# Vector-engine construction of the turned one-hot tiles in the scores-and-messages pass, now with an accumulator output

A Trainium2 kernel in raw Bass, reviewed for correctness before it was run.

## The reference

~~~python
import numpy as np
import jax
import jax.numpy as jnp
def _softmax(x, axis=-1):
    return jax.nn.softmax(x, axis=axis)
def _gelu(x):
    return jax.nn.gelu(x, approximate=True)
def _silu(x):
    return jax.nn.silu(x)
def _sigmoid(x):
    return jax.nn.sigmoid(x)
def _layernorm(x, axis=-1, eps=1e-05):
    m = jnp.mean(x, axis=axis, keepdims=True)
    v = jnp.var(x, axis=axis, keepdims=True)
    return (x - m) / jnp.sqrt(v + eps)
def _scatter_add(tgt, idx, src, axis=0):
    return tgt.at[idx].add(src)
def _segment_sum(src, seg, n):
    return jax.ops.segment_sum(src, seg, n)
kernel_name = 'mk_gnn_resnorm_d2_gnn_r8_275127'
def setup_inputs(seed: int=0):
    np.random.seed(seed)
    _w = jnp.asarray
    def _rec_inputs():
        import jax
        import jax.numpy as jnp
        _gk = jax.random.key(seed)
        x = -0.0005121 + 1.001 * jax.random.normal(jax.random.fold_in(_gk, 1), (12500, 32), jnp.float32)
        src = jax.random.randint(jax.random.fold_in(_gk, 2), (200000,), 0, 12500, jnp.int32)
        dst = jnp.minimum((12500 * jax.random.uniform(jax.random.fold_in(_gk, 3), (200000,)) ** 2.0).astype(jnp.int32), 99999)
        _o = jnp.argsort(dst, stable=True)
        src = src[_o]
        dst = dst[_o]
        edge_attr3_2x32 = -8.16379e-05 + 0.999858 * jax.random.normal(jax.random.fold_in(_gk, 12), (200000, 2, 32), jnp.float32)
        return (x, src, dst, edge_attr3_2x32)
    x, src, dst, edge_attr3_2x32 = _rec_inputs()
    def _L0_gnn_setup():
        import jax, jax.numpy as jnp
        import numpy as np
        N_NODES = 12500
        N_EDGES = 200000
        D_IN, D_HID, D_OUT = (32, 64, 32)
        def sage_conv(x, edge_index, W_l, b_l, W_r, num_segments):
            src, dst = (edge_index[0], edge_index[1])
            agg = jax.ops.segment_sum(x[src], dst, num_segments=num_segments)
            return agg @ W_l.T + b_l + x @ W_r.T
        key = jax.random.key(seed)
        ks = jax.random.split(key, 8)
        x = jax.random.normal(ks[0], (N_NODES, D_IN), dtype=jnp.float32)
        edge_index = jax.random.randint(ks[1], (2, N_EDGES), 0, N_NODES, dtype=jnp.int64)
        s_in = 1.0 / np.sqrt(D_IN)
        s_hid = 1.0 / np.sqrt(D_HID)
        W_l_in = jax.random.normal(ks[2], (D_HID, D_IN), dtype=jnp.float32) * s_in
        b_l_in = jnp.zeros((D_HID,), dtype=jnp.float32)
        W_r_in = jax.random.normal(ks[3], (D_HID, D_IN), dtype=jnp.float32) * s_in
        W_l_out = jax.random.normal(ks[4], (D_OUT, D_HID), dtype=jnp.float32) * s_hid
        b_l_out = jnp.zeros((D_OUT,), dtype=jnp.float32)
        W_r_out = jax.random.normal(ks[5], (D_OUT, D_HID), dtype=jnp.float32) * s_hid
        return {'x': x, 'edge_index': edge_index, 'W_l_in': W_l_in, 'b_l_in': b_l_in, 'W_r_in': W_r_in, 'W_l_out': W_l_out, 'b_l_out': b_l_out, 'W_r_out': W_r_out}
    _L0_gnn_all = _L0_gnn_setup()
    _L0_gnn_in = {k: v for k, v in _L0_gnn_all.items() if k in ('W_l_in', 'b_l_in', 'W_r_in', 'W_l_out', 'b_l_out', 'W_r_out')}
    del _L0_gnn_all
    def _L1_gnn_setup():
        import jax, jax.numpy as jnp
        import numpy as np
        N = 6250
        E = 200000
        H = 2
        F = 32
        IN = 32
        OUT = 32
        NEG_SLOPE = 0.2
        key = jax.random.key(seed)
        ks = jax.random.split(key, 11)
        s = 0.1
        return {'feat': jax.random.normal(ks[0], (N, IN), jnp.float32), 'r_feat': jax.random.normal(ks[1], (E, H, F), jnp.float32), 'src': jax.random.randint(ks[2], (E,), 0, N), 'dst': jax.random.randint(ks[3], (E,), 0, N), 'W1': jax.random.normal(ks[4], (IN, OUT), jnp.float32) * s, 'b1': jnp.zeros((OUT,), jnp.float32), 'W2s': jax.random.normal(ks[5], (IN, H * F), jnp.float32) * s, 'b2s': jnp.zeros((H * F,), jnp.float32), 'W2d': jax.random.normal(ks[6], (IN, H * F), jnp.float32) * s, 'b2d': jnp.zeros((H * F,), jnp.float32), 'attn': jax.random.normal(ks[7], (1, H, F), jnp.float32) * s}
    _L1_gnn_all = _L1_gnn_setup()
    _L1_gnn_in = {k: v for k, v in _L1_gnn_all.items() if k in ('W1', 'b1', 'W2s', 'b2s', 'W2d', 'b2d', 'attn')}
    del _L1_gnn_all
    return {'x': x, 'src': src, 'dst': dst, 'edge_attr3_2x32': edge_attr3_2x32, 'L0_gnn_W_l_in': _L0_gnn_in['W_l_in'], 'L0_gnn_b_l_in': _L0_gnn_in['b_l_in'], 'L0_gnn_W_r_in': _L0_gnn_in['W_r_in'], 'L0_gnn_W_l_out': _L0_gnn_in['W_l_out'], 'L0_gnn_b_l_out': _L0_gnn_in['b_l_out'], 'L0_gnn_W_r_out': _L0_gnn_in['W_r_out'], 'L1_gnn_W1': _L1_gnn_in['W1'], 'L1_gnn_b1': _L1_gnn_in['b1'], 'L1_gnn_W2s': _L1_gnn_in['W2s'], 'L1_gnn_b2s': _L1_gnn_in['b2s'], 'L1_gnn_W2d': _L1_gnn_in['W2d'], 'L1_gnn_b2d': _L1_gnn_in['b2d'], 'L1_gnn_attn': _L1_gnn_in['attn']}
def reference(x, src, dst, edge_attr3_2x32, L0_gnn_W_l_in, L0_gnn_b_l_in, L0_gnn_W_r_in, L0_gnn_W_l_out, L0_gnn_b_l_out, L0_gnn_W_r_out, L1_gnn_W1, L1_gnn_b1, L1_gnn_W2s, L1_gnn_b2s, L1_gnn_W2d, L1_gnn_b2d, L1_gnn_attn):
    import jax
    import jax.numpy as jnp
    def _L0_gnn_ref(x, edge_index, W_l_in, b_l_in, W_r_in, W_l_out, b_l_out, W_r_out):
        import jax, jax.numpy as jnp
        import numpy as np
        N_NODES = 12500
        N_EDGES = 200000
        D_IN, D_HID, D_OUT = (32, 64, 32)
        def sage_conv(x, edge_index, W_l, b_l, W_r, num_segments):
            src, dst = (edge_index[0], edge_index[1])
            agg = jax.ops.segment_sum(x[src], dst, num_segments=num_segments)
            return agg @ W_l.T + b_l + x @ W_r.T
        n = x.shape[0]
        h = sage_conv(x, edge_index, W_l_in, b_l_in, W_r_in, n)
        h = jax.nn.relu(h)
        out = sage_conv(h, edge_index, W_l_out, b_l_out, W_r_out, n)
        return out
    def _L1_gnn_ref(feat, r_feat, src, dst, W1, b1, W2s, b2s, W2d, b2d, attn):
        import jax, jax.numpy as jnp
        import numpy as np
        N = 6250
        E = 200000
        H = 2
        F = 32
        IN = 32
        OUT = 32
        NEG_SLOPE = 0.2
        n = feat.shape[0]
        feat_src = (feat @ W2s + b2s).reshape(n, H, F)
        feat_dst = (feat @ W2d + b2d).reshape(n, H, F)
        en = feat_src[src]
        ev = feat_dst[dst]
        e = jax.nn.leaky_relu(en + ev, negative_slope=NEG_SLOPE)
        e = jnp.sum(e * attn, axis=-1, keepdims=True)
        m = jax.ops.segment_max(e, dst, num_segments=n)
        m = jnp.where(jnp.isfinite(m), m, 0.0)
        ee = jnp.exp(e - m[dst])
        denom = jax.ops.segment_sum(ee, dst, num_segments=n)
        alpha = ee / jnp.maximum(denom[dst], 1e-09)
        msg = jax.nn.softmax(en * r_feat * alpha, axis=-1)
        g_agg = jax.ops.segment_sum(msg, dst, num_segments=n)
        g_sum = jnp.sum(g_agg, axis=1)
        rst = (feat + g_sum) @ W1 + b1
        return rst
    edge_index = jnp.stack([src, dst])
    x = _layernorm(x + _L0_gnn_ref(x, edge_index, L0_gnn_W_l_in, L0_gnn_b_l_in, L0_gnn_W_r_in, L0_gnn_W_l_out, L0_gnn_b_l_out, L0_gnn_W_r_out), axis=-1)
    x = _layernorm(x + _L1_gnn_ref(x, edge_attr3_2x32, src, dst, L1_gnn_W1, L1_gnn_b1, L1_gnn_W2s, L1_gnn_b2s, L1_gnn_W2d, L1_gnn_b2d, L1_gnn_attn), axis=-1)
    return x
_drawn_inputs = setup_inputs
def setup_inputs(seed=0):
    import zlib
    import numpy as np
    out = dict(_drawn_inputs(seed))
    spreads = {'L0_gnn_b_l_in': (0.0, 0.296),
     'L0_gnn_b_l_out': (0.0, 0.8),
     'L1_gnn_b1': (0.0, 0.1),
     'L1_gnn_b2s': (0.0, 0.8),
     'L1_gnn_b2d': (0.0, 0.8)}
    factors = {'edge_attr3_2x32': 8.0, 'L1_gnn_W2s': 8.0, 'L1_gnn_W2d': 8.0, 'L1_gnn_attn': 8.0}
    for name, (base, spread) in spreads.items():
        noise = np.random.default_rng([zlib.crc32(name.encode()), seed]).standard_normal(out[name].shape)
        drawn = base * np.exp(spread * noise) if base else spread * noise
        out[name] = jnp.asarray(drawn.astype(out[name].dtype))
    for name, factor in factors.items():
        out[name] = (out[name] * factor).astype(out[name].dtype)
    return out
~~~

## The kernel before

This version passed the check below.

Parts that the change does not touch are left out, as marked.

~~~python
import concourse.bass as bass
from concourse import mybir
from concourse.alu_op_type import AluOpType as ALU
from contextlib import ExitStack
F32 = mybir.dt.float32
I32 = mybir.dt.int32
BF16 = mybir.dt.bfloat16
F16 = mybir.dt.float16
ACT = mybir.ActivationFunctionType
AX = mybir.AxisListType
DVE_ENGINE = [mybir.EngineType.DVE]
SP_ENGINE = [mybir.EngineType.SP]
P = 128
HEAD = 4
K = 4
GROUP = P * K
WINDOW = 128
SLOTS = 4
SG = 2
ST = SG * K
IG = SLOTS * SG
F = 32
HID = 64
H = 2
ROW = HID + H
PART = 3
BEFORE = 3
SROWS = 32
HALF = GROUP // 2
APIECE = 2 * SROWS
BIG = 1.0e38
EPS = 1e-5
SLOPE = 0.2
SCRATCH = 16432
CLAMPED = "set-up clamps the starts"
NOWHERE = 1 << 20
CLASSES = ((2, 64, 64), (4, 160, 32), (6, 160, 20), (8, 144, 16), (10, 156, 12), (12, 120, 10), (14, 180, 9),
           (16, 112, 8), (18, 56, 7))
FIRST_TILES = 1032
STORED = 48
PAIR = 65536.0
UNPAIR = float(1 << 24)
HEAD_TILES = sum(tiles for _, tiles, _ in CLASSES)
WIDEST = max(span for span, _, _ in CLASSES) // 2
assert all(span % 2 == 0 for span, _, _ in CLASSES)
CELLS = 1000
ALL_HIGHS = 100
BANK = 512
RING = 4
LEAD = 2
LOWS = 4
QUARTERS = 4
SHARES = 2 * QUARTERS
# ... lines 54 to 190 left out
def build(nc, x, src, dst, edge_attr, wl_in, bl_in, wr_in, wl_out, bl_out, wr_out,
          w1, b1, w2s, b2s, w2d, b2d, attn, out):
    N, E = x.shape[0], src.shape[0]
    IT, G, J, NCH = sizes(N, E)
    LONG = K * GROUP
    NK = NCH * K
    assert NK == ALL_HIGHS
    FULLJ, RESTJ = E // LONG, E % LONG
    assert J <= P and RESTJ % K == 0 and N % K == 0
    y_dram = nc.dram_tensor("y_scratch", (NCH * GROUP, F), F32, kind="Internal").ap()
    x_dram = nc.dram_tensor("x_parts", (NCH * GROUP, 3 * F), BF16, kind="Internal").ap()
    ys_dram = nc.dram_tensor("y_parts", (NCH * GROUP, 3 * F), BF16, kind="Internal").ap()
    fs_dram = nc.dram_tensor("fs_scratch", (NCH * GROUP, ROW), F32, kind="Internal").ap()
    fd_dram = nc.dram_tensor("fd_scratch", (NCH * GROUP, ROW), F32, kind="Internal").ap()
    dst_dram = nc.dram_tensor("dst_scratch", ((BEFORE + G + SROWS + 1) * GROUP,), I32, kind="Internal").ap()
    dcol_dram = nc.dram_tensor("dst_columns", (P, G * K), F32, kind="Internal").ap()
    drow_dram = nc.dram_tensor("dst_rows", (J, LONG), F32, kind="Internal").ap()
    rel_dram = nc.dram_tensor("rel_scratch", (IT * SLOTS + 2, ST * P), F16, kind="Internal").ap()
    e_dram = nc.dram_tensor("scores_scratch", (G * GROUP, H), F32, kind="Internal").ap()
    nd_dram = nc.dram_tensor("stats_scratch", (NCH * GROUP, 2 * H), F32, kind="Internal").ap()
    with ExitStack() as whole:
        def sb(name, shape, dt=F32, ctx=whole):
            return ctx.enter_context(nc.sbuf_tensor(name, shape, dt))
        by_slot = {stage: [whole.enter_context(nc.semaphore(f"{stage}_gathered{s}")) for s in range(SLOTS)]
                   for stage in ("sum_x", "sum_y", "scores")}
        alone = {stage: whole.enter_context(nc.semaphore(f"{stage}_gathered"))
                 for stage in ("all_x", "all_y", "scores", "messages")}
        last_stored = whole.enter_context(nc.semaphore("last_stored"))
        spent = []
        def new_sem(ctx, name):
            sem = ctx.enter_context(nc.semaphore(name))
# ... lines 222 to 231 left out
        unit_col = sb("unit_col", [P, 1])
        pid = sb("pid", [P, 1])
        ones = sb("ones", [1, P])
        attn_sb = sb("attn_sb", [P, HID])
# ... lines 236 to 252 left out
        JH = -(-T1 // 16)
        assert T1 % ST == 0 and NK * 5 <= 512 and 1024 < T1 <= 1024 + P
        HT = JH * 16
        COUNTS = NK * P
        count_dram = nc.dram_tensor("count_scratch", (STORED, P, NK * P), F16, kind="Internal").ap()
# ... lines 258 to 278 left out
        BIG_W = 2 * F + 2 * ROW
# ... lines 280 to 283 left out
        with ExitStack() as ctx:
# ... lines 285 to 308 left out
            ps_t = ctx.enter_context(nc.psum_tensor("ps_t", [P, 16, P], F32))
            ps_w = ctx.enter_context(nc.psum_tensor("ps_w", [P, 4, 128], F32))
            ps_b = ctx.enter_context(nc.psum_tensor("ps_b", [P, 512], F32))
            ps_s = ctx.enter_context(nc.psum_tensor("ps_starts", [P, 2, 512], F32))
            CLASS_COLUMNS = len(CLASSES) * P
# ... lines 314 to 355 left out
            CHECKS = 4 + 2 * bool(rest_rows)
# ... lines 357 to 433 left out
            def _(act):
# ... lines 435 to 469 left out
                act.wait_ge(steps_made, 1)
                act.activation(steps[0:J, :], steps[0:J, :], ACT.Relu, scale=-1.0, accum_out=bad[0:J, 0:1])\
                   .then_inc(checked, 1)
                act.wait_ge(rel_made, 1)
                act.activation(seen[0][:, 0:full_groups, :], dst_rel[:, 0:full_groups, :], ACT.Relu, scale=-1.0,
                               accum_out=bad[:, 1:2]).then_inc(checked, 1)
                act.activation(seen[1][:, 0:full_groups, :], dst_rel[:, 0:full_groups, :], ACT.Relu,
                               bias=beyond[:, 0:1], accum_out=bad[:, 2:3]).then_inc(checked, 1)
                if rest_rows:
                    partial = dst_rel[0:rest_rows, full_groups, :]
                    act.activation(seen[0][0:rest_rows, full_groups, :], partial, ACT.Relu, scale=-1.0,
                                   accum_out=bad[0:rest_rows, 5:6]).then_inc(checked, 1)
                    act.activation(seen[1][0:rest_rows, full_groups, :], partial, ACT.Relu,
                                   bias=beyond[0:rest_rows, 0:1], accum_out=bad[0:rest_rows, 6:7]).then_inc(checked, 1)
                act.wait_ge(offset_made, 1)
                act.activation(dst_v[:, 0:T1], dst_v[:, 0:T1], ACT.Relu, bias=unit_col[:, 0:1], accum_out=bad[:, 4:5])\
                   .then_inc(checked, 1)
                act.wait_ge(x_less, 2)
# ... lines 488 to 497 left out
            def _(dve):
# ... lines 499 to 509 left out
                dve.wait_ge(iotas, 2)
                link(dve.tensor_copy(pid[:, :], pid_i[:, :]))
                link(dve.tensor_scalar(ident[:, :], iota_i[:, :], pid[:, 0:1], None, ALU.is_equal))
                dve.tensor_copy(iota[:, :], iota_i[:, 0:WINDOW])
                dve.memset(spread_i, 1).then_inc(within_made, 1)
# ... lines 515 to 548 left out
                dve.wait_ge(within_made, 3 + 2 * len(CLASSES))
                dve.tensor_scalar(spread_f, spread_i, 0, None, ALU.is_equal)
                dve.wait_ge(columns_loaded, len(CLASSES) * 16)
                dve.tensor_copy(column_f[:, :], column_i[:, :])
# ... lines 553 to 643 left out
                if ends_of_parts:
                    a, b = ends_of_parts[0], ends_of_parts[-1] + 1
                    link(dve.tensor_tensor(bad_row[:, 1:1 + len(ends_of_parts)], win_f[:, a:b:PART * IG],
                                           win_f[:, a - 2:b - 2:PART * IG], ALU.is_equal))
                    link(dve.tensor_reduce(bad_row[:, 0:1], bad_row[:, 0:1 + len(ends_of_parts)], AX.X, ALU.max))
                dve.tensor_scalar(general[:, :], bad_row[:, 0:1], 1.0, None, ALU.min)
# ... lines 650 to 707 left out
        TURN, APART = 150, 20
        NS = IT * SLOTS
# ... lines 710 to 712 left out
        PADS = ST - real_tiles(NS - 1)
        def segment_sum_pass(tag, table_dram, values, plan, store):
# ... lines 715 to 722 left out
            with ExitStack() as ctx:
# ... lines 724 to 728 left out
                ps_c = [ctx.enter_context(nc.psum_tensor(f"{tag}_ps_c{i}", [P, 2, 512], F32)) for i in range(3)]
                ps_d = ctx.enter_context(nc.psum_tensor(f"{tag}_ps_d", [P, 512], F32))
                ps_s = ctx.enter_context(nc.psum_tensor(f"{tag}_ps_s", [P, 512], F32))
# ... lines 732 to 745 left out
                opened, padded, cells_made, counted, kept, multiplied, summed_up, windowed, \
                    head_added, onehot_ready, summed, tail_added, turned, placed, quarter_used, distant, lent_ready = map(sem, (
                        "opened", "padded", "cells_made", "counted", "kept", "multiplied",
                        "summed_up", "windowed", "head_added", "onehot_ready", "summed", "tail_added", "turned", "placed",
                        "quarter_used", "distant", "lent_ready"))
                stored = [sem("stored0"), last_stored]
# ... lines 752 to 835 left out
                def _(pe):
# ... lines 837 to 848 left out
                    for step in range(plan.steps):
# ... lines 850 to 884 left out
                        for i, t in taken.get(step, ()):
                            if t == 0:
                                if i < lent:
                                    pe.wait_ge(lent_ready, i + 1)
                                else:
                                    pe.wait_ge(onehot_ready, i - lent + 1)
                                if i >= 2:
                                    pe.wait_ge(tail_added, (i - 1) * SG * len(takes))
# ... lines 893 to 898 left out
                def _(dve):
                    def make_onehot(i):
                        if i >= 2:
                            dve.wait_ge(summed, i - 1)
                        dve.tensor_tensor(
                            marks[:, i % 2, :, :], wide(iota[:, :], 1, [P, ST, WINDOW]),
                            wide(dst_rel[:, (n0 + i) * SG:(n0 + i + 1) * SG, :].rearrange("p g k -> p (g k)"), 2,
                                 [P, ST, WINDOW]), ALU.is_equal).then_inc(onehot_ready, 1)
                    def counted_to(tile):
                        return head.items[head.item_of[tile]]["last"] + 1 - plan.first_unit
                    def make_lows(group):
# ... lines 910 to 913 left out
                        dve.tensor_tensor(lows[:, group % RING, :, :], wide(count_up[:, 0:P], 1, [P, LOWS, P]),
                                          wide(head_low[:, tiles], 2, [P, LOWS, P]), ALU.is_equal)
                    def make_cells(n):
                        item = head.items[n]
# ... lines 918 to 922 left out
                        for i, tile in enumerate(item["tiles"]):
                            width = item["pairs"] * NK
                            d = dve.tensor_scalar(cells[:, n % RING, i * width:(i + 1) * width], count_up[:, 0:width],
                                                  head_key[:, tile:tile + 1], head_weight[:, tile:tile + 1],
                                                  ALU.is_equal, ALU.mult)
                        d.then_inc(cells_made, 1)
                    if not read:
# ... lines 930 to 934 left out
                    for step in range(plan.steps):
# ... lines 936 to 939 left out
                        for b in plan.parts_at.get(step, ()):
# ... lines 941 to 945 left out
                            dve.tensor_scalar(places[0:columns, j % 2, :], iota[0:columns, :],
                                              head_rel[0:columns, b:b + 1], UNPAIR, ALU.is_equal, ALU.mult)
                            dve.tensor_reduce(sums[0:columns, j % 2, :], product_of(j)[0:columns, :]
                                              .rearrange("p (w f) -> p f w", w=3), AX.X, ALU.add).then_inc(summed_up, 1)
# ... lines 950 to 982 left out
        NB = NK
        SLOT = SG * GROUP
# ... lines 985 to 990 left out
        def general_sum(tag, rows, table, slots, fill, cleared):
            with ExitStack() as ctx:
                rel = sb(f"{tag}_rel", [P, ST], F32, ctx)
                ps = ctx.enter_context(nc.psum_tensor(f"{tag}_ps", [rows, WINDOW], F32))
                sem = lambda n: new_sem(ctx, f"{tag}_{n}")
                zeroed, begun, dst_in, asked, onehot_ready, summed, added, stepped = map(sem, (
                    "zeroed", "begun", "dst_in", "asked", "onehot_ready", "summed", "added", "stepped"))
                programs = fill(ctx, asked)
                block = ctx.enter_context(nc.Block())
# ... lines 1000 to 1024 left out
                def _(pe):
                    def body(n, left):
                        pe.wait_ge(programs["filled"], (n + 1) * programs["signals"])
                        pe.sem_inc(begun, 1)
                        with pe.Fori(0, NB) as b:
                            pe.wait_ge(onehot_ready, n * NB + b + 1)
                            for t in range(ST):
                                m = pe.matmul(ps[:, :], gath[:, 0, t, 0:rows], onehot[:, 0, t, :],
# ... lines 1033 to 1036 left out
                def _(dve):
                    with only_if_general(dve):
                        done(dve, dve.memset(table[0:cleared, :], 0.0), zeroed, 1)
                    def body(n, left):
# ... lines 1041 to 1043 left out
                        with dve.Fori(0, NB) as b:
                            step = n * NB + b + 1
                            dve.tensor_tensor(onehot[:, 0, :, :], wide(iota[:, :], 1, [P, ST, WINDOW]),
                                              wide(rel[:, :], 2, [P, ST, WINDOW]), ALU.is_equal)\
                               .then_inc(onehot_ready, 1)
                            dve.wait_ge(summed, step)
                            at = table[0:rows, bass.ds(b * WINDOW, WINDOW)]
# ... lines 1051 to 1271 left out
        with ExitStack() as ctx:
# ... lines 1273 to 1283 left out
            SPAN = 4
            spans = [slice(c, min(c + SPAN, NCH)) for c in range(0, NCH, SPAN)]
            ps_h = [ctx.enter_context(nc.psum_tensor(f"ps_h{i}", [P, GROUP], F32)) for i in range(2)]
            ps_t = [ctx.enter_context(nc.psum_tensor(f"ps_t{i}", [P, GROUP], F32)) for i in range(2)]
            ps_y = ctx.enter_context(nc.psum_tensor("ps_y", [P, K, SPAN, F], F32))
            ps_b = [ctx.enter_context(nc.psum_tensor(f"ps_b{i}", [P, 512], F32)) for i in range(3)]
# ... lines 1290 to 1465 left out
        with ExitStack() as ctx:
            BUFS = 4
# ... lines 1468 to 1470 left out
            ps = [ctx.enter_context(nc.psum_tensor(f"ps_n{i}", [P, K, 256], F32)) for i in range(4)]
# ... lines 1472 to 1492 left out
            def _(act):
# ... lines 1494 to 1496 left out
                for c in range(NCH):
                    act.wait_ge(projected, c + 1)
                    for k in range(K):
                        a = act.activation(squares[:, c % 2, k, :], ps[c % 4][:, k, 0:F], ACT.Square,
                                           accum_out=var[:, c * K + k:c * K + k + 1])
                    a.then_inc(squared, 1)
                    if c:
# ... lines 1504 to 1541 left out
                    pool.tensor_scalar(placed[:, c * GROUP:(c + 1) * GROUP].rearrange("j (k p) -> j k p", k=K),
                                       dst_rows[:, c * GROUP:(c + 1) * GROUP].rearrange("j (p k) -> j k p", k=K),
                                       float(2 * WINDOW), -1.0, ALU.min, ALU.max).then_inc(places_made, 1)
                pool.memset(e_tab[:, :, :, :], 0.0)
                for c in range(NCH):
                    pool.wait_ge(projected, c + 1)
                    pool.memset(table_a[0:HID, c * GROUP:(c + 1) * GROUP], 0.0)
            @block.sync
            def _(sp):
                sp.wait_ge(pads_set, 1)
                sp.dma_start(dst_rows[0:full, :], drow_dram[0:full, :]).then_inc(rows_loaded, 16)
                sp.dma_start(dst_rows[full:J, :], drow_dram[full:J, :]).then_inc(rows_loaded, 16)
                for c in range(NCH):
                    if c == 6:
                        sp.wait_ge(places_made, 2 + K)
                        rows = rel_dram.rearrange("(j a) q -> j (a q)", a=2)
                        sp.dma_start(rows[0:full, :], placed[0:full, :]).then_inc(places_stored, 16)
                        sp.dma_start(rows[full:J + 1, :], placed[full:J + 1, :]).then_inc(places_stored, 16)
                    sp.wait_ge(taken, c + 1)
                    for which, table in enumerate((fs_dram, fd_dram)):
                        sp.dma_start(table[c * GROUP:(c + 1) * GROUP, :].rearrange("(p k) f -> p (k f)", k=K),
                                     fsd[:, c % BUFS, which, :, :].rearrange("p k f -> p (k f)")).then_inc(stored[c % BUFS], 16)
                sp.wait_ge(places_stored, 32)
                for i in range(BUFS):
                    sp.wait_ge(stored[i], (NCH + BUFS - 1 - i) // BUFS * 32)
        LAG = (PART + 1) * SLOTS + 1
        TAIL = NS - LAG
        IN_SCRATCH, IN_SPARE, IN_NODES = 13, 5, 6
        KEPT = SLOTS + IN_SCRATCH + IN_SPARE + IN_NODES
        AGROUPS = 64
        assert PART * IG + BEFORE <= SROWS and IT > PART + 3
        with ExitStack() as ctx:
            def take(at, *shape):
                size = 1
                for d in shape:
                    size *= d
                piece = scratch[:, at:at + size]
                if len(shape) == 2:
                    piece = piece.rearrange("p (a b) -> p a b", a=shape[0])
                elif len(shape) == 3:
                    piece = piece.rearrange("p (a b c) -> p a b c", a=shape[0], b=shape[1])
                return piece, at + size
            oht, at = take(0, 2, ST, P)
            oh_msg, at = take(at, 2, ST, WINDOW)
            kept_scratch, at = take(at, IN_SCRATCH, ST, ROW)
            r, at = take(at, SLOTS, ST, HID)
            a_flat, at = take(at, AGROUPS * K * H)
            a_tab = a_flat.rearrange("p (g k h) -> p g k h", k=K, h=H)
            lrelu, at = take(at, ST, H * (F + 1))
            e_row, at = take(at, HALF)
            f_row, at = take(at, HALF)
            back, at = take(at, HALF)
            cont, at = take(at, HALF + 1)
            cneg, at = take(at, HALF + 1)
            isend, at = take(at, HALF)
            dst_f, at = take(at, HALF + 1)
            staged, at = take(at, K * P)
            stacked, at = take(at, P // 2)
            dst_i = dst_f.bitcast(I32)
            kept_nodes = nodes[:, :, :, :].rearrange("p c k f -> p (c k f)")[:, 0:IN_NODES * ST * ROW]\
                .rearrange("p (s t f) -> p s t f", s=IN_NODES, t=ST)
            assert at <= SCRATCH
            fdw = sb("fdw", [WINDOW, SLOTS, SG, ROW], F32, ctx)
            kept_spare = sb("kept_spare", [P, IN_SPARE, ST, ROW], F32, ctx)
            top = sb("top", [P, ST * H], F32, ctx)
            weight = sb("weight", [P, SLOTS, ST * H], F32, ctx)
            bias = sb("bias", [P, SLOTS, ST * H], F32, ctx)
            total = sb("total", [P, SLOTS, ST * H], F32, ctx)
            ends = sb("ends", [P, 4], F32, ctx)
            rowd = sb("rowd", [1, 13, P + 2], F32, ctx)
            FIRST, LAST, SAME, JOIN, NEXT, BOTH, BOTHN, NBOTH, NBOTHN, NJOIN, NNEXT, VALUE, STATE = range(13)
            saved = sb("saved", [1, 2, H], F32, ctx)
            cin = sb("cin", [1, P], F32, ctx)
            ps_e = [[ctx.enter_context(nc.psum_tensor(f"ps_e{i}{g}", [P, K, P], F32)) for g in range(SG)]
                    for i in range(2)]
            rel_rows = onehot[:, :, :, :].rearrange("p a b c -> p (a b c)").bitcast(F16)\
                .rearrange("p (s q) -> p s q", s=SLOTS)
            ps_m = [ctx.enter_context(nc.psum_tensor(f"ps_m{i}", [HID, 512], F32)) for i in range(2)]
            ps_s = ctx.enter_context(nc.psum_tensor("ps_s", [P, K, P], F32))
            ps_r = ctx.enter_context(nc.psum_tensor("ps_r", [P, 512], F32))
            def sem(n):
                return new_sem(ctx, f"e_{n}")
            gathered = by_slot["scores"]
            fd_loaded = [sem(f"fd_loaded{s}") for s in range(SLOTS)]
            onehot_ready, opened = sem("onehot_ready"), sem("opened")
            rel_loaded = [sem(f"rel_loaded{s}") for s in range(SLOTS)]
            spread, spread_used = ([sem(f"{n}{g}") for g in range(SG)] for n in ("spread", "spread_used"))
            masked, scored = sem("masked"), sem("scored")
            dst_in, masks_made, s_link, e_turned, ends_ready, ends_turned, cin_ready, cin_turned, shifted, \
                exped, a_ready, a_turned, a_copied, s_set, e_staged = map(sem, (
                    "dst_in", "masks_made", "s_link", "e_turned", "ends_ready", "ends_turned", "cin_ready",
                    "cin_turned", "shifted", "exped", "a_ready", "a_turned", "a_copied", "s_set", "e_staged"))
            loaded = [sem(f"loaded{s}") for s in range(SLOTS)]
            (multiplied, top_ready, bias_ready, exp_done, sum_ready, rec_ready, msg_ready, oh_msg_ready, summed,
             added) = map(sem, ("multiplied", "top_ready", "bias_ready", "exp_done", "sum_ready", "rec_ready",
                                "msg_ready", "oh_msg_ready", "summed", "added"))
            centred, scaled, distant = sem("centred"), sem("scaled"), sem("distant")
            oh_msg_vector, msg_vector = sem("oh_msg_vector"), sem("msg_vector")
            block = ctx.enter_context(nc.Block())
            r_view = edge_attr.rearrange("e h f -> e (h f)")
            def walk(engine, before, step, lag=LAG):
                for it in range(IT):
                    before(it)
                    for s in range(SLOTS):
                        m = it * SLOTS + s
                        piece = (it // PART - 1, s) if it and it % PART == 0 else None
                        step(m, m - lag if m >= lag else None, s, piece)
                tail(engine, before, step, lag)
            def tail(engine, before, step, lag=LAG):
                n = NS - lag
                for piece in range(SLOTS):
                    before(("tail", n))
                    step(None, n, n % SLOTS, ((IT - 1) // PART, piece))
                    n += 1
                for n in range(n, NS + 3):
                    before(("tail", n))
                    step(None, n, n % SLOTS, None)
            def on_vector(n, turn):
                return isinstance(n, int) and TAIL + SLOTS + 2 <= n < NS and n % 3 == turn
            def onehot_on_vector(n):
                return on_vector(n, 0) or (0 < n <= TAIL and n % 2 == 0)
            def onehots_by_vector(n):
                return sum(onehot_on_vector(i) for i in range(n + 1))
            def scaled_by_vector(n):
                return sum(scaled_on_vector(i) for i in range(n + 1))
            def scaled_on_vector(n):
                return on_vector(n, 1)
            def rows_of(n):
                q = n % KEPT
                if q < SLOTS:
                    return gath[:, q, :, :]
# ... lines 1673 to 1700 left out
            def _(sp):
                AHEAD = LAG - 1
# ... lines 1703 to 1721 left out
                def step(m, n, s, piece):
# ... lines 1723 to 1737 left out
                    if m is not None:
                        if m + 2 < NS:
                            if m >= 2:
                                sp.wait_ge(onehot_ready, m - 1)
                            load_places(m + 2, (s + 2) % SLOTS)
                    if piece:
# ... lines 1744 to 1789 left out
            def _(pe):
                def step(m, n, s, piece):
                    if m is not None:
# ... lines 1793 to 1798 left out
                        pe.wait_ge(fd_loaded[s], slot_count(m, s, 16 * SG))
                        pe.wait_ge(onehot_ready, m + 1)
                        for g in range(SG):
                            for k in range(K):
# ... lines 1803 to 1836 left out
                        for k in range(K):
                            t = pe.matmul(ps_s[:, k, 0:APIECE], staged[:, k * P:(k + 1) * P], stacked,
                                          start=True, stop=True)
                        t.then_inc(e_turned, 1)
                        pe.wait_ge(ends_ready, part * 5 + 1)
                        pe.transpose(ps_r[0:1, 0:P], ends[:, 0:1], ident[:, :])
                        pe.transpose(ps_r[0:1, P:2 * P], ends[:, 1:2], ident[:, :]).then_inc(ends_turned, 1)
                    if piece == 1:
                        out_and_back(0)
                        out_and_back(1)
                    if piece == 2:
                        out_and_back(2)
                        out_and_back(3)
                    if piece == 3:
                        pe.wait_ge(a_ready, part + 1)
                        for a in range(2):
                            for k in range(K):
                                t = pe.matmul(ps_s[a * APIECE:(a + 1) * APIECE, k, 0:APIECE], e_row[:, k:HALF:K],
                                              ident[:, a:P:2], start=True, stop=True)
                        t.then_inc(a_turned, 1)
                walk(pe, lambda it, messages=True: None, step)
            @block.scalar
            def _(act):
                def make_onehot(to, n):
                    places = dst_rel[:, bass.ds(n * SG, SG), :].rearrange("p g k -> p (g k)")
                    for t in range(ST):
                        far = act.activation(to[:, t, :], iota[:, :], ACT.Square, bias=places[:, t:t + 1], scale=-1.0)
                    far.then_inc(distant, 1)
                    act.wait_ge(distant, n + 1 - onehots_by_vector(n))
                    act.activation(to, to, ACT.Relu, bias=unit_col[:, 0:1], scale=-2.0).then_inc(oh_msg_ready, 1)
                def step(m, n, s, piece):
                    if exists(n, 1) and not onehot_on_vector(n - 1):
                        if after(n, 3):
                            act.wait_ge(summed, n - 2)
                        make_onehot(oh_msg[:, (s - 1 - (0 if m is None else LAG)) % SLOTS % 2, :, :], n - 1)
                    if exists(n, 0):
                        q = s if m is None else (s - LAG) % SLOTS
                        if m is None:
                            act.wait_ge(scaled, n - (TAIL - 1))
                            act.activation(rows_of(n)[:, :, 0:HID], rows_of(n)[:, :, 0:HID], ACT.Exp).then_inc(exp_done, 1)
                        else:
                            act.wait_ge(bias_ready, n + 1)
                        for i in range(ST * H if m is not None else 0):
                            rows = rows_of(n)[:, i // H, i % H * F:(i % H + 1) * F]
                            e = act.activation(rows, rows, ACT.Exp, bias=bias[:, q, i:i + 1],
                                               scale=weight[:, q, i:i + 1],
                                               accum_out=total[:, q, i:i + 1] if i < K * H else None)
                        if m is not None:
                            e.then_inc(exp_done, 1)
                    if piece:
                        softmax(*piece)
                def softmax(part, piece):
                    if piece == 1:
                        act.wait_ge(shifted, part + 1)
                        act.activation(e_row, e_row, ACT.Exp).then_inc(exped, 1)
                walk(act, lambda it, messages=True: None, step)
            @block.vector
            def _(dve):
                link = Link(dve, s_link)
                starts, base = [], [0]
                def make_turned(m, s):
                    dve.wait_ge(rel_loaded[s], slot_count(m, s, 16))
                    if after(m, 2):
                        dve.wait_ge(spread[SG - 1], m - 1)
                    dve.tensor_scalar(oht[:, s % 2, :, :].rearrange("w t p -> w (t p)"), rel_rows[:, s, :],
                                      pid[:, 0:1], None, ALU.is_equal).then_inc(onehot_ready, 1)
                def before(it, messages=True):
                    if not messages:
                        return
                    if isinstance(it, tuple):
                        n = it[1]
                    else:
                        n = it * SLOTS - LAG
                    if isinstance(n, int):
                        if n + SLOTS - 1 < 3:
                            return
                        if base[0] is not None and 0 <= (n - 3) * SG - base[0] < IG and isinstance(it, tuple):
                            return
                        n = min(max(n - 3, 0), NS - SLOTS)
                        base[0] = n * SG
                        first = n * SG
                    else:
                        base[0] = None
                        first = (n - 3) * SG
                    starts[:] = nc.values_load_multi_w_load_instructions(
                        win[0:1, bass.ds(first, IG)], engines=DVE_ENGINE, min_val=0, max_val=N,
                        skip_runtime_bounds_check_because=CLAMPED)[1]
                def step(m, n, s, piece):
                    q = s if m is None else (s - LAG) % SLOTS
                    q1 = (q - 1) % SLOTS
                    if exists(n, 0):
                        dve.wait_ge(loaded[n % SLOTS], landed(n))
                        feats = rows_of(n)[:, :, 0:HID]
                        dve.tensor_tensor(feats, feats, r[:, n % SLOTS, :, :], ALU.mult).then_inc(multiplied, 1)
                    if m is not None:
                        if m + 1 < NS:
                            make_turned(m + 1, (s + 1) % SLOTS)
                    if exists(n, 0):
                        dve.wait_ge(multiplied, n + 1)
                        dve.tensor_reduce(top[:, :] if m is not None else bias[:, q, :],
                                          rows_of(n)[:, :, 0:HID].rearrange("p t (h f) -> p t h f", h=H), AX.X,
                                          ALU.max).then_inc(top_ready, 1)
                    if exists(n, 0) and m is not None:
                        dve.tensor_copy(weight[:, q, :],
                                        attention_of(n))
                        dve.wait_ge(top_ready, n + 1)
                        dve.scalar_tensor_tensor(bias[:, q, :], top[:, :], -1.0,
                                                 attention_of(n),
                                                 ALU.mult, ALU.mult).then_inc(bias_ready, 1)
                    if m is not None:
                        if after(m, 1):
                            dve.wait_ge(scored, m)
                        for g in range(SG):
                            dve.wait_ge(spread[g], m + 1)
                            parts = lrelu[:, g * K:(g + 1) * K, :].rearrange("p t (h f) -> p t h f", h=H)
                            for h in range(H):
                                dve.scalar_tensor_tensor(parts[:, :, h, 0:F], ps_e[s % 2][g][:, :, h * F:(h + 1) * F], 0.0,
                                                         wide(attn_sb[:, h * F:(h + 1) * F], 1, [P, K, F]),
                                                         ALU.max, ALU.mult).then_inc(masked, 1)
                            dve.tensor_copy(parts[:, :, :, F], ps_e[s % 2][g][:, :, HID:ROW])\
                               .then_inc(spread_used[g], 1)
                    if m is not None:
                        dve.wait_ge(masked, (m + 1) * (SG * H))
                        dve.wait_ge(spread_used[SG - 1], m + 1)
                        to = e_tab[:, bass.ds(m * SG + BEFORE, SG), :, :].rearrange("p g k h -> p (g k h)")
                        dve.tensor_reduce(to, lrelu.rearrange("p t (h f) -> p (t h) f", h=H), AX.X, ALU.add)\
                           .then_inc(scored, 1)
                    if piece:
                        softmax(*piece)
                    if exists(n, 1) and onehot_on_vector(n - 1):
                        if after(n, 3):
                            dve.wait_ge(summed, n - 2)
                        dve.tensor_tensor(
                            oh_msg[:, q1 % 2, :, :], wide(iota[:, :], 1, [P, ST, WINDOW]),
                            wide(dst_rel[:, (n - 1) * SG:n * SG, :].rearrange("p g k -> p (g k)"), 2, [P, ST, WINDOW]),
                            ALU.is_equal).then_inc(oh_msg_vector, 1)
                    if exists(n, 1):
                        first = K if m is not None else 0
# ... lines 1975 to 2037 left out
                def softmax(part, piece):
                    if piece == 0:
# ... lines 2040 to 2049 left out
                        link(dve.tensor_tensor(cont[:, 1:HALF], dst_i[:, 1:HALF], dst_i[:, 0:HALF - 1],
                                               ALU.is_equal))
                        dve.tensor_tensor(isend, dst_i[:, 1:HALF + 1], dst_i[:, 0:HALF], ALU.not_equal)\
                           .then_inc(masks_made, 1)
# ... lines 2054 to 2058 left out
                        link(dve.tensor_copy(rowd[0:1, FIRST:LAST + 1, 0:P],
                                             ps_r[0:1, 0:2 * P].rearrange("a (w j) -> a w j", w=2)))
                        dve.tensor_tensor(row(SAME), row(FIRST), row(LAST), ALU.is_equal)
                        link(dve.tensor_tensor(row(JOIN, 1), row(FIRST, 1), row(LAST, 0, P - 1), ALU.is_equal))
                        link(dve.memset(row(JOIN, APIECE, APIECE + 1), 0.0))
                        link(dve.tensor_copy(row(NEXT, 0, P - 1), row(JOIN, 1)))
# ... lines 2065 to 2099 left out
        with ExitStack() as ctx:
            SPAN = 4
# ... lines 2102 to 2105 left out
            ps_t = [ctx.enter_context(nc.psum_tensor(f"ps_out_t{i}", [P, GROUP], F32)) for i in range(2)]
            ps = [ctx.enter_context(nc.psum_tensor(f"ps_out{i}", [P, K, SPAN, F], F32)) for i in range(2)]
# ... lines 2108 to 2204 left out
_INS = ["x", "src", "dst", "edge_attr3_2x32", "L0_gnn_W_l_in", "L0_gnn_b_l_in", "L0_gnn_W_r_in", "L0_gnn_W_l_out",
        "L0_gnn_b_l_out", "L0_gnn_W_r_out", "L1_gnn_W1", "L1_gnn_b1", "L1_gnn_W2s", "L1_gnn_b2s", "L1_gnn_W2d",
        "L1_gnn_b2d", "L1_gnn_attn"]
def kernel(**inputs):
# ... lines 2209 to 2213 left out
    for name in _INS:
        a = np.ascontiguousarray(inputs[name])
        arrays[f"in_{name}"] = a
        args.append(nc.dram_tensor(f"in_{name}", a.shape, mybir.dt.from_np(a.dtype), kind="ExternalInput").ap())
    out = nc.dram_tensor("out", arrays["in_x"].shape, F32, kind="ExternalOutput").ap()
# ... lines 2219 to 2221 left out
~~~

## The change

The edge pass builds, for each slot, a one-hot tile from the stored fp16 places by comparing them with the partition index. The change has the same instruction also write a per-partition count of matches to a small new tensor, by passing 0.0 and `ALU.add` and naming an accumulator output. The one-hot values stay as they were. A `tensor_scalar` that writes its accumulator does not enter the two-port modes, so the comparison should stop locking GpSimd out of the shared SBUF ports while gathers are being issued.

~~~diff
--- before.py
+++ after.py
@@ -1603,8 +1603,9 @@
             assert at <= SCRATCH
             fdw = sb("fdw", [WINDOW, SLOTS, SG, ROW], F32, ctx)
             kept_spare = sb("kept_spare", [P, IN_SPARE, ST, ROW], F32, ctx)
             top = sb("top", [P, ST * H], F32, ctx)
+            matches = sb("matches", [P, 1], F32, ctx)
             weight = sb("weight", [P, SLOTS, ST * H], F32, ctx)
             bias = sb("bias", [P, SLOTS, ST * H], F32, ctx)
             total = sb("total", [P, SLOTS, ST * H], F32, ctx)
             ends = sb("ends", [P, 4], F32, ctx)
@@ -1898,9 +1899,10 @@
                     dve.wait_ge(rel_loaded[s], slot_count(m, s, 16))
                     if after(m, 2):
                         dve.wait_ge(spread[SG - 1], m - 1)
                     dve.tensor_scalar(oht[:, s % 2, :, :].rearrange("w t p -> w (t p)"), rel_rows[:, s, :],
-                                      pid[:, 0:1], None, ALU.is_equal).then_inc(onehot_ready, 1)
+                                      pid[:, 0:1], 0.0, ALU.is_equal, ALU.add, accum_out=matches[:, 0:1])\
+                       .then_inc(onehot_ready, 1)
                 def before(it, messages=True):
                     if not messages:
                         return
                     if isinstance(it, tuple):
~~~

## The check

The check is the build for the chip, then a run in the instruction-level simulator with its race detector on. The run must end, and the outputs must be finite and agree with the reference within bounds. The ways it can end:

A. it passes
B. a data race: two accesses to the same memory (SBUF, PSUM or DRAM) that nothing orders, a PSUM bank conflict among them
C. a semaphore race: a wait that different increments can meet, or an increment or clear that is not ordered with a wait and can change what the wait sees
D. deadlock or hang: instructions wait on each other for ever, whether the build finds the cycle, the simulator stops, or the run times out
E. NaN or inf turns up in an output or on the way
F. wrong values: finite, but they differ from the reference by more than the check allows
G. a read of memory that was never written or still holds another tile's data, or an access out of bounds
H. the build refuses the kernel: no space, an operand or instruction that the hardware rules do not allow, or a check of the builder such as low-precision accumulation
I. the chip stops the program with an error

## The review, before the run

The change adds `matches`, a `[P, 1]` fp32 tensor, and makes every `make_turned` call write it. Nothing reads it.

**Values.** `(rel == pid) + 0.0` is still exactly 0 or 1. If `op1` serves only as the reduction, the elementwise output is also unchanged. The scalar operands are a `[P, 1]` fp32 pointer and an immediate. The accumulator is fp32 and its largest possible count is 1024, so precision is not a concern. Shapes are unchanged: `rel_rows[:, s, :]` holds `ST*P` = 1024 fp16 values and `oht` flattens to 1024.

**Uninitialised reads.** No code reads `matches`. The accumulator should start afresh in each instruction; `total` on ScalarE is used the same way, with no memset visible in the excerpt.

**Space.** The tensor needs 4 bytes per partition plus any padding. SBUF looks crowded, since kept rows are spread over `scratch`, `nodes` and `kept_spare`. The scratch carving comes to 16419 of 16432 and is not touched. A refusal is possible but unlikely.

**Semaphores.** There is still one `onehot_ready` increment per call. PE's `pe.wait_ge(onehot_ready, m + 1)` and SP's `sp.wait_ge(onehot_ready, m - 1)` count as before. No wait was added, so no new cycle can form.

**`oht` reuse.** It alternates on `s % 2`, and `dve.wait_ge(spread[SG - 1], m - 1)` closes the reuse two slots later. This is unchanged.

**`matches` reuse.** This is the place to distrust. `oht` has two halves but `matches` has one, so call m+1 writes the bytes of call m. The waits inside `make_turned` are sized for distance two:
- `spread[SG-1] >= m-1` proves only that call m-2 finished.
- `rel_loaded` for slot m comes from a load that waits for `onehot_ready >= m-3`, so it proves only call m-4.

Neither orders call m after call m-1.

In later trips other waits close the gap. Step m-1 issues `make_turned(m)`, then four `scalar_tensor_tensor` instructions that increment `masked`, then `dve.wait_ge(masked, (m + 1) * (SG * H))` with the step's own m, that is `m * (SG * H)`. Those instructions follow `make_turned(m)` on the same engine, and the kernel already relies on a later instruction's increment covering earlier ones. An example is `weight`, which is published to ScalarE through `bias_ready`. So `make_turned(m+1)` in step m is ordered after `make_turned(m)` for m ≥ 1. Once messages run, the `top_ready` wait gives a second order.

The first pair has no such wait. Step m makes the tile for m+1, so tile 0 must be made before the walk. In step 0, `n` is `None`, so the multiply and its waits are skipped. `before(0)` returns early, and the next Vector work is `make_turned(1, 1)`. For m = 1 the `after(m, 2)` guard is false. The only wait left is `rel_loaded[1]`, a DMA for slot 1 that does not depend on tile 0. Two Vector instructions therefore write `matches[:, 0:1]` with no completion wait between them.

Program order on the Vector engine or on ScalarE is not treated as enough in this kernel. `dve.wait_ge(scored, m)` guards a same-engine overwrite of `lrelu`. The linked write of `JOIN` before the linked `memset` of one of its columns is a same-engine write after write. The throwaway outputs `seen[0]`, `seen[1]` and `squares[:, c % 2, k, :]` are kept apart, though the visible code never reads them back. The Trainium skill's Vector engine page likewise says that the drain between Vector operations does not make the first one's data visible.

The remaining doubt is twofold. The Vector prologue is not shown, and a linked instruction between tile 0 and the walk would order the pair. The detector may also accept same-engine writes in order. A two-column `matches` indexed by `s % 2` would remove the question.

Chances: A 35%, B 53%, C 1%, D 1%, E 1%, F 2%, G 2%, H 5%, I 0%.

Forecast: B

## The result

The version failed with a data race.

~~~text
RaceCondition: Single-core race (core 0)
WRITE(matches) without proper synchronization with prior op WRITE(matches) which is DVE instruction #3131, but this WRITE is only synchronized with DVE instructions through #3129.
Prior Instruction I-61464 : DVE TensorScalarPtr wait:S[e_rel_loaded0]>=16 out=[dt.float32@scratch_set:[[16432, 128], [1, 1024]], dt.float32@matches_set:[[1, 128], [1, 1]]] in=[dt.float16@onehot_set:[[4096, 128], [1, 1024]], dt.float32@pid_set:[[1, 128], [1, 1]], 0] op0=AluOpType.is_equal reverse0=False op1=AluOpType.add reverse1=False apply_transpose=False is_tensor_scalar_addr=False is_scalar_tensor_tensor=False is_tensor_tensor_scan=False negate_second_output=False  update:S[e_onehot_ready]++1
Current Instruction I-61466 : DVE TensorScalarPtr wait:S[e_rel_loaded1]>=16 out=[dt.float32@scratch_set+1024:[[16432, 128], [1, 1024]], dt.float32@matches_set:[[1, 128], [1, 1]]] in=[dt.float16@onehot_set+1024:[[4096, 128], [1, 1024]], dt.float32@pid_set:[[1, 128], [1, 1]], 0] op0=AluOpType.is_equal reverse0=False op1=AluOpType.add reverse1=False apply_transpose=False is_tensor_scalar_addr=False is_scalar_tensor_tensor=False is_tensor_tensor_scan=False negate_second_output=False  update:S[e_onehot_ready]++1
~~~

## The repair

A later version passed the same check. Against the failing version:

~~~diff
--- before.py
+++ after.py
@@ -1598,19 +1598,19 @@
             staged, at = take(at, K * P)
             stacked, at = take(at, P // 2)
             dst_i = dst_f.bitcast(I32)
             kept_nodes = nodes[:, :, :, :].rearrange("p c k f -> p (c k f)")[:, 0:IN_NODES * ST * ROW]\
                 .rearrange("p (s t f) -> p s t f", s=IN_NODES, t=ST)
             assert at <= SCRATCH
             fdw = sb("fdw", [WINDOW, SLOTS, SG, ROW], F32, ctx)
             kept_spare = sb("kept_spare", [P, IN_SPARE, ST, ROW], F32, ctx)
             top = sb("top", [P, ST * H], F32, ctx)
-            matches = sb("matches", [P, 1], F32, ctx)
+            matches = sb("matches", [P, 2], F32, ctx)
             weight = sb("weight", [P, SLOTS, ST * H], F32, ctx)
             bias = sb("bias", [P, SLOTS, ST * H], F32, ctx)
             total = sb("total", [P, SLOTS, ST * H], F32, ctx)
             ends = sb("ends", [P, 4], F32, ctx)
             rowd = sb("rowd", [1, 13, P + 2], F32, ctx)
             FIRST, LAST, SAME, JOIN, NEXT, BOTH, BOTHN, NBOTH, NBOTHN, NJOIN, NNEXT, VALUE, STATE = range(13)
             saved = sb("saved", [1, 2, H], F32, ctx)
             cin = sb("cin", [1, P], F32, ctx)
             ps_e = [[ctx.enter_context(nc.psum_tensor(f"ps_e{i}{g}", [P, K, P], F32)) for g in range(SG)]
@@ -1894,19 +1894,19 @@
             @block.vector
             def _(dve):
                 link = Link(dve, s_link)
                 starts, base = [], [0]
                 def make_turned(m, s):
                     dve.wait_ge(rel_loaded[s], slot_count(m, s, 16))
                     if after(m, 2):
                         dve.wait_ge(spread[SG - 1], m - 1)
                     dve.tensor_scalar(oht[:, s % 2, :, :].rearrange("w t p -> w (t p)"), rel_rows[:, s, :],
-                                      pid[:, 0:1], 0.0, ALU.is_equal, ALU.add, accum_out=matches[:, 0:1])\
+                                      pid[:, 0:1], 0.0, ALU.is_equal, ALU.add, accum_out=matches[:, s % 2:s % 2 + 1])\
                        .then_inc(onehot_ready, 1)
                 def before(it, messages=True):
                     if not messages:
                         return
                     if isinstance(it, tuple):
                         n = it[1]
                     else:
                         n = it * SLOTS - LAG
                     if isinstance(n, int):
~~~

## Which parts matter

Each of these was run through the same check:

- only the part of the repair at lines 1607 to 1607 (from `matches = sb("matches", [P, 1], F32, ctx)`) of the failing version: failed with a data race, as before
- only the part of the repair at lines 1903 to 1903 (from `pid[:, 0:1], 0.0, ALU.is_equal, ALU.add, accum_out=matches[:, 0:1])\`) of the failing version: was refused by the build ("IndexError: slice (Some(1), Some(2), None) for dimension 1 is out of range [0, 1] for [128, 1] /   line 2098, in _: walk(dve, before, step) /   line 1649, in walk: step(m, m - lag if m >= lag else None, s, piece)")

## Why

The added accumulator output gives every call of `make_turned` one destination, `accum_out=matches[:, 0:1]`. The main output `oht[:, s % 2, :, :]` has two halves, and the waits in the function are sized for two halves. Call m therefore writes the same `matches` bytes as call m-1, and `make_turned` has no wait that orders neighbouring calls.

The message names the first pair. The prior instruction waits for `S[e_rel_loaded0]>=16` and writes `scratch_set` from its start. The current one waits for `S[e_rel_loaded1]>=16` and writes at `scratch_set+1024`. One half of `oht` is 8 × 128 = 1024 elements, so these are slots 0 and 1 on their first loads, that is tiles 0 and 1.

Step m makes tile m+1, so tile 0 is made before the walk. In step 0, `before(0)` computes n = 0 × 4 − 17 = −17. Then `n + SLOTS - 1` is −14, which is below 3, and it returns. With `m >= lag` false, `n` is `None`, so the `multiplied` work is skipped, and `make_turned(1, 1)` follows.

Its `spread` wait sits behind `if after(m, 2):`, which does not hold for m = 1. The one wait left is on the slot 1 load, which says nothing about the completion of tile 0. The tool puts it in numbers: the prior write is DVE #3131 and the current one is synchronized only through #3129. Program order on the Vector engine did not count.

Before the change the same pair was harmless, because tiles 0 and 1 go to different halves of `oht`.

The repair has two lines. `matches = sb("matches", [P, 2], F32, ctx)` makes a second column, and `accum_out=matches[:, s % 2:s % 2 + 1]` picks it. SLOTS is 4, so `s % 2` equals m % 2 and a column is written again only two calls later.

That distance is the one the existing wait covers. Call m waits for `spread[SG - 1]` to reach m-1, so PE has done its steps 0 to m-2. PE's step m-2 waited for `pe.wait_ge(onehot_ready, m + 1)` with its own m, that is m-1 increments. Those are calls 0 to m-2, so call m-2 has finished.

Both lines are needed, as the runs of the parts show. Widening alone still sends every call to column 0 and fails with the same race. Indexing alone is refused by the build, because column 1 of a one-column tensor is out of range. That refusal arises in `step` under `walk(dve, before, step)`, which fits tile 1 being made there.

The repair cures the unordered pair rather than hiding it: tiles 0 and 1 no longer share bytes, and calls two apart are ordered by a wait. No line that the change leaves alone can read `matches`, since the change itself introduces it. The column index therefore alters no output.

One point stays open. Later neighbouring calls look ordered by `dve.wait_ge(masked, (m + 1) * (SG * H))`, whose increments come after `make_turned(m+1)` in the same step. The tool reported only the first pair, so whether later pairs would also have been reported was not run.

## On a chip

Harm is unlikely: nothing reads `matches`, so whichever write lands last changes no result, and the `oht` halves are as well ordered as before the change. This rests on the code. The Trainium skill's page "VectorE: DVE Perf Modes" measures stale same-engine reads after writes without a semaphore, but nothing shown measures two same-engine writes to one address.

## The review in hindsight

The review forecast B and named the pair that the tool reported. The deciding step was the comparison of buffer depth with wait distance: "`oht` has two halves but `matches` has one". It then walked step 0 with numbers and found that "The only wait left is `rel_loaded[1]`, a DMA for slot 1 that does not depend on tile 0."

It also separated this start-up pair from the later trips, where the `masked` wait stands between calls. A look at the steady state alone would have closed the suspicion wrongly.

Both doubts it kept were fair: the Vector prologue is among the lines left out, and the detector's view of same-engine writes had only indirect support in the kernel's habits. The message settles both, with #3131 against #3129. The remedy it proposed, two columns indexed by `s % 2`, is the repair that passed.

## What to carry to other kernels

When an instruction gains a second output, such as an accumulator, compare its number of copies with the main output's, and check that the waits order each reuse of it, after its earlier write and after any reader of its own. An output that nobody reads still counts as a write, and here two writes from one engine to the same bytes were reported as unordered, because the wait between them did not depend on the first one's completion. Trace the first trips separately, because work done before the loop, skipped work and guards such as `after(m, 2)` can leave out waits that later trips have.
